# A change to a kernel

A Trainium2 kernel in raw Bass. Each change is traced through the code before it is run; then its result is given, and at the end why.

## The kernel

This version passes the check below. Parts that the changes do not touch are left out, as marked.

~~~python
from collections import namedtuple
from contextlib import ExitStack
import concourse.bass as bass
from concourse import mybir
F32 = mybir.dt.float32
BF16 = mybir.dt.bfloat16
I32 = mybir.dt.int32
U16 = mybir.dt.uint16
ALU = mybir.AluOpType
ACT = mybir.ActivationFunctionType
AX_X = mybir.AxisListType.X
P = 128
TOPK = 8
# ... lines 14 to 23 stand in the diff
def hold(eng, sem):
    eng.sem_inc(sem, 1)
class Chain:
    def __init__(self, eng, sem, held):
        self.eng, self.sem, self.held = eng, sem, held
        self.n, self.beside = 0, None
    def did(self, instruction):
        instruction.then_inc(self.sem, 1)
        self.n += 1
    def settle(self):
        if self.beside:
            self.beside()
        need(self.eng, self.sem, self.n)
# ... lines 37 to 39 left out
def gated_block(nc, x, ctx, attn_w, cols, wq, keys_t, table, last_row, wg_t, wu_t, wd_t,
                consts, iota8, CG, out):
    B, _, D = x.shape
    HEADS = keys_t.shape[1] // 2
    NH2 = 2 * HEADS
    KN = wq.shape[0]
    NKEYS = keys_t.shape[2]
# ... lines 47 to 79 stand in the diff
        def bank(name):
            return stack.enter_context(nc.psum_tensor(name, [P, 512], F32))
        def sem(name):
            return stack.enter_context(nc.semaphore(name))
        attn_sb = sb("attn_sb", [P, 4, P])
        wzt_sb = sb("wzt_sb", [P, P])
        cols_sb = sb("cols_sb", [P, 4])
        gains = sb("gains", [P, 2])
        gain_gamma = sb("gain_gamma", [P, 1])
        gain_beta = sb("gain_beta", [P, 1])
        wk_sb = sb("wk_sb", [P, KT, NH2 * NKEYS])
        wg_sb = sb("wg_sb", [P, KT, INTER])
        wu_sb = sb("wu_sb", [P, KT, INTER])
        wd_sb = sb("wd_sb", [P, PARTS, D])
        consts_sb = sb("consts_sb", [P, 2, P])
        iota_sb = sb("iota_sb", [P, TOPK], U16)
        ident = consts_sb[:, 0, :]
        group_mean = consts_sb[:, 1, :]
        wp_attn, wg_attn, wt_attn, wz_attn = (attn_sb[:, k, :] for k in range(4))
        last_sb = sb("last_sb", [P, 2 * D])
# ... lines 100 to 117 stand in the diff
        sc = sb("sc", [P, 32])
        top = sb("top", [P, NH2, TOPK])
        top_ix = sb("top_ix", [P, NH2, TOPK], U16)
        pair_sum = sb("pair_sum", [P, HEADS, TOPK, TOPK])
        best = sb("best", [P, HEADS, TOPK])
        best_ix = sb("best_ix", [P, SLOTS], U16)
# ... lines 124 to 127 left out
        picked = sb("picked", [P, NH2 * TOPK, TOPK], BF16)
        key_no = sb("key_no", [P, NH2 * TOPK])
        prob = sb("prob", [P, SLOTS])
        clamped = sb("clamped", [P, SLOTS])
        exp_sum = sb("exp_sum", [P, HEADS])
        exp_inv = sb("exp_inv", [P, HEADS])
# ... lines 134 to 150 stand in the diff
        cols_loaded = sem("cols_loaded")
        keys_loaded = sem("keys_loaded")
        last_loaded = sem("last_loaded")
        mlp_loaded = sem("mlp_loaded")
        consts_loaded = sem("consts_loaded")
        stored = [sem("stored0"), sem("stored1")]
        gains_ready = sem("gains_ready")
        setup_dve = sem("setup_dve")
        wzt_ps_ready = sem("wzt_ps_ready")
        wzt_ready = sem("wzt_ready")
        wk_ps_ready = sem("wk_ps_ready")
        wk_ready = sem("wk_ready")
        attn_steps = sem("attn_steps")
        ffn_steps = sem("ffn_steps")
        dve_held = sem("dve_held")
        pool_held = sem("pool_held")
# ... lines 167 to 173 stand in the diff
        xc_used = sem("xc_used")
        affine_ready = sem("affine_ready")
# ... lines 176 to 183 stand in the diff
        gathered = [sem(f"gathered{g}") for g in range(RING)]
        dots_ready = sem("dots_ready")
        silu_ready = sem("silu_ready")
        w_ready = sem("w_ready")
# ... lines 188 to 207 stand in the diff
                need(sp, xc_used, i - 1)
                sp.dma_start(x_sb[:, i % 2, :], x[i, :, :]).then_inc(x_loaded[i % 2], 16)
                sp.dma_start(ctx_sb[:, i % 2, :], ctx[i, :, :]).then_inc(x_loaded[i % 2], 16)
            def store(i):
                sp.wait_ge(finished, i + 1)
                sp.dma_start(out[i, :, :], x1_of(i)).then_inc(stored[i % 2], 16)
            load(0)
            sp.dma_start(attn_sb[:, :, :], attn_w).then_inc(attn_loaded, 16)
            sp.dma_start(keys_sb, keys_t).then_inc(keys_loaded, 16)
            sp.dma_start(wq_sb, wq).then_inc(keys_loaded, 16)
            load(1)
            sp.dma_start(wg_sb[:, :, :], wg_t).then_inc(mlp_loaded, 16)
# ... lines 220 to 232 stand in the diff
        def _(pool):
            for g in range(RING):
                pool.memset(rows[:, GS * g:GS * (g + 1), :], 0.0).then_inc(rows_cleared, 1)
            pool.wait_ge(rows_cleared, RING)
            for c in range(B):
                pool.wait_ge(idx_ready, c + 1)
                for g in range(GROUPS):
                    n = GROUPS * c + g
                    need(pool, rows_used, n - RING + 1)
                    hold(pool, pool_held)
                    for j in range(GS):
                        pool.indirect_dma_start(
                            rows[:, GS * (n % RING) + j, :], None, table,
                            bass.IndirectOffsetOnAxis(ap=idx[:, c % 2, GS * g + j:GS * g + j + 1], axis=0),
                            bounds_check=LAST - 1, oob_is_err=False).then_inc(gathered[n % RING], 16)
        @block.vector
        def _(dve):
            attn_chain = Chain(dve, attn_steps, dve_held)
# ... lines 251 to 260 left out
            def normed(chain, src, k):
                mean, half_var = mv[:, k, 0:1], sc[:, 8 * k:8 * k + 1]
                rstd = sc[:, 8 * k + 1:8 * k + 2]
# ... lines 264 to 272 left out
            sum_g, mean_g = sc[:, 16:17], sc[:, 17:18]
            dm, q_var, half_att2, half_var_x, rs_x = (sc[:, k:k + 1] for k in range(18, 23))
            scale_x, shift_x = sc[:, 23:24], sc[:, 24:25]
            def norm_x(i):
                dve.wait_ge(x_loaded[i % 2], 32 * (i // 2 + 1))
                mean, rstd = normed(attn_chain, x_sb[:, i % 2, :], 0)
# ... lines 279 to 298 stand in the diff
                dve.scalar_tensor_tensor(out=q_var, in0=dm, scalar=dm, in1=var_c, op0=ALU.mult,
                                         op1=ALU.add).then_inc(q_ready, 1)
                k = (ATT_SCALE * CG) ** 2 / 2
                attn_chain.did(dve.tensor_scalar(half_att2, sum_g, sum_g, k, ALU.mult, ALU.mult))
# ... lines 303 to 309 stand in the diff
                dve.wait_ge(affine_ready, i + 1)
                attn_chain.did(dve.scalar_tensor_tensor(out=shift_x, in0=scale_x, scalar=mean_g, in1=gain_beta[:, :],
                                                        op0=ALU.mult, op1=ALU.subtract))
            def residual(i):
                dve.wait_ge(att_ready, i + 1)
                dve.wait_ge(xc_used, i + 1)
# ... lines 316 to 342 stand in the diff
                    top[:, 0:HEADS, :].unsqueeze(3).broadcast_to([P, HEADS, TOPK, TOPK]),
                    top[:, HEADS:NH2, :].unsqueeze(2).broadcast_to([P, HEADS, TOPK, TOPK]), ALU.add))
                ffn_chain.settle_apart()
                sums = pair_sum[:, :, :, :].rearrange("p h a b -> p h (a b)")
                for hd in range(HEADS):
                    made = dve.max(best[:, hd, :], sums[:, hd, :])
                ffn_chain.did(made)
                ffn_chain.settle_apart()
                for hd in range(HEADS):
                    made = dve.max_index(best_ix[:, TOPK * hd:TOPK * (hd + 1)], best[:, hd, :], sums[:, hd, :])
                ffn_chain.did(made)
                dve.tensor_tensor(shifted[:, :, :], best[:, :, :], best[:, :, 0:1].broadcast_to([P, HEADS, TOPK]),
                                  ALU.subtract).then_inc(shift_ready, 1)
            def decode(i):
                ffn_chain.settle()
                ffn_chain.did(dve.tensor_scalar(rank[:, 0:SLOTS], best_ix[:, :], 3, None, ALU.logical_shift_right))
                ffn_chain.did(dve.tensor_scalar(rank[:, SLOTS:2 * SLOTS], best_ix[:, :], TOPK - 1, None, ALU.bitwise_and))
                ffn_chain.settle()
                ffn_chain.did(dve.tensor_tensor(onehot[:, :, :],
                                            rank[:, :].unsqueeze(2).broadcast_to([P, NH2 * TOPK, TOPK]),
# ... lines 363 to 369 stand in the diff
                                            ALU.mult))
                ffn_chain.settle()
                ffn_chain.did(dve.tensor_reduce(key_no[:, :], picked[:, :, :], AX_X, ALU.add))
                ffn_chain.settle()
                dve.scalar_tensor_tensor(out=idx[:, i % 2, :], in0=key_no[:, 0:SLOTS], scalar=float(NKEYS),
                                         in1=key_no[:, SLOTS:2 * SLOTS], op0=ALU.mult, op1=ALU.add).then_inc(idx_ready, 1)
            def shares(i):
# ... lines 377 to 391 left out
                ffn_chain.settle()
            def dot(c, s):
                n = GROUPS * c + s // GS
                if s % GS == 0:
                    need(dve, dots_ready, n)
# ... lines 397 to 404 stand in the diff
                c, g = divmod(n, GROUPS)
# ... lines 406 to 521 stand in the diff
            def silu_dots(n):
# ... lines 523 to 529 stand in the diff
                need(act, rows_used, n + 1 - DIAGS)
                for j in range(0 if g == 0 else 1, GS + 1):
                    made = act.activation(diag[:, n % DIAGS, j - 1, :] if j else diag_last[:, :], ident, ACT.Copy,
                                          scale=w[:, c % 2, GS * g + j:GS * g + j + 1])
# ... lines 534 to 645 stand in the diff
                    place = NH2 * kt + ph
                    made = pe.matmul(wk_banks[place // 4][:, NKEYS * (place % 4):NKEYS * (place % 4 + 1)],
# ... lines 648 to 688 stand in the diff
    from concourse import mybir as _mybir
    from concourse.bass_utils import run_bass_kernel_spmd
    a = {k: np.asarray(v) for k, v in inputs.items()}
# ... lines 692 to 695 left out
    kt = d // c
# ... lines 697 to 730 left out
~~~

## The check

Each version is built for the chip and then run in the instruction-level simulator with its race detector on. The run must end, and the outputs must be finite and agree with the reference within bounds. A version can fail by a data race, a semaphore race, a deadlock, NaN or inf, wrong values, a read of memory that it has not written, or a refusal by the build. The simulator fills memory that was never written with NaN and refuses most reads of bytes that still belong to an earlier tile.

## Change 1, to the kernel above

~~~diff
--- before.py
+++ after.py
@@ -14,10 +14,14 @@
 EPS = 1e-5
 ATT_SCALE = 0.125
 MINUS_GUESS = float(0x5F3759DF - (1 << 22) - (1 << 31))
-BATCH = 4
-NORM_X, PRODUCTS, SUMS, MEANS, VAR, AFFINE, RESIDUAL = range(1, 8)
-NORM_H, TURN, SIMS, TOPS, PAIRS, DECODE, SHARES = 0, 0, 1, 2, 3, 4, 5
-ADD_EXPERTS = 2
+PAIR = 2
+NORM_X, GZ, PRODUCT, COPY_GZ, SUMS, MEANS, SPREAD, VAR, AFFINE, SCALE_Z, RESIDUAL = (
+    -28, -28, -26, -26, -24, -23, -21, -21, -19, -18, -17)
+NORM_H, TURN, COPY_HT, SIMS, TOPS, PAIRS, EXPS, DECODE, SHARES = -15, -14, -12, (-11, -10), (-9, -8), -6, -5, -5, -2
+SILU, WEIGH, DIAG, EXPERTS = 1, 1, 2, 3
+UP, UP_SILU, GATE = (-1, 4, 7, 12), 2, 2
+DOWN, FINISH = (16, 20), (18, 22)
+FOLD = -22
 def need(eng, sem, value):
     if value > 0:
         eng.wait_ge(sem, value)
@@ -47,33 +51,44 @@
     INTER = wg_t.shape[2]
     KT = D // P
     PARTS = INTER // P
+    FILLS = len(UP)
     SLOTS = HEADS * TOPK
     GS = 4
     GROUPS = SLOTS // GS
     EXPERTS = table.shape[0]
     LAST = EXPERTS - 1
-    RING = 8
-    DIAGS = 3
-    X1S = 12
-    BATCHES = B // BATCH
-    assert GROUPS == PARTS == 8 and B % BATCH == 0
-    up_at, down_at = {}, {}
-    for b in range(BATCHES):
-        begin = GROUPS * (BATCH * b + 2) + 2
-        for q in range(PARTS):
-            up_at[begin + (4 * q if b + 1 < BATCHES else 3 * q // 2)] = b, q
-        for t in range(BATCH):
-            down_at[GROUPS * (BATCH * b + 6) + 1 + 2 * t if b + 1 < BATCHES else GROUPS * B - 2 + t] = BATCH * b + t
-    assert len(up_at) == BATCHES * PARTS and len(down_at) == B
+    RING = 12
+    DIAGS = 4
+    X1S = 6
+    HS = 3
+    SUMS_AT_ONCE = 2
+    PAIRS_OF = B // PAIR
+    assert GROUPS == PARTS == 8 and B % PAIR == 0 and FILLS * PAIR == PARTS
+    BEGIN, END = NORM_X, GROUPS * B + FINISH[1] + 1
+    def tile_at(t, place):
+        i, rest = divmod(t - place, GROUPS)
+        return i if rest == 0 and 0 <= i < B else None
+    def part_at(t, later):
+        for q in range(FILLS):
+            b, rest = divmod(t - UP[q] - later, GROUPS * PAIR)
+            if rest == 0 and 0 <= b < PAIRS_OF:
+                return b, q
+        return None
+    def end_at(t, places):
+        for k in range(PAIR):
+            b, rest = divmod(t - places[k], GROUPS * PAIR)
+            if rest == 0 and 0 <= b < PAIRS_OF:
+                return PAIR * b + k
+        return None
+    def group_at(t, later):
+        return t - later if 0 <= t - later < GROUPS * B else None
     a_fill = {}
-    for seg in range(GROUPS * B):
-        if seg == 0:
-            a_fill["turn", 0] = len(a_fill)
-        if seg % GROUPS == TURN and seg // GROUPS + 1 < B:
-            a_fill["turn", seg // GROUPS + 1] = len(a_fill)
-        if seg in up_at:
-            a_fill["gate", up_at[seg]] = len(a_fill)
-    assert len(a_fill) == B + BATCHES * PARTS
+    for t in range(BEGIN, END):
+        if part_at(t, 0) is not None:
+            a_fill["gate", part_at(t, 0)] = len(a_fill)
+        if tile_at(t, TURN) is not None:
+            a_fill["turn", tile_at(t, TURN)] = len(a_fill)
+    assert len(a_fill) == B + FILLS * PAIRS_OF
     with ExitStack() as stack:
         def sb(name, shape, dt=F32):
             return stack.enter_context(nc.sbuf_tensor(name, shape, dt))
@@ -100,18 +115,19 @@
         x_sb = sb("x_sb", [P, 2, D])
         ctx_sb = sb("ctx_sb", [P, 2, D])
         x1 = sb("x1", [P, X1S, D])
-        h = sb("h", [P, 2, D])
-        ht = sb("ht", [P, 2, KT, BATCH * P])
+        h = sb("h", [P, HS, D])
+        ht = sb("ht", [P, 2, KT, PAIR * P])
         idx = sb("idx", [P, 2, SLOTS], I32)
         pv = sb("pv", [P, 2, SLOTS + 1])
-        dots = sb("dots", [P, 2, SLOTS + 1])
+        dots = sb("dots", [P, HS, SLOTS + 1])
         silu = sb("silu", [P, 2, SLOTS + 1])
         w = sb("w", [P, 2, SLOTS + 1])
         xn = sb("xn", [P, D])
-        g_copy = sb("g_copy", [P, D])
-        y_sb = sb("y_sb", [P, D])
+        gz_copy = sb("gz_copy", [P, 2, 2 * D])
+        y_sb = sb("y_sb", [P, 2, D])
         att_out = sb("att_out", [P, D])
-        products = sb("products", [P, GS, D])
+        products = sb("products", [P, GS, D], BF16)
+        last_product = sb("last_product", [P, D], BF16)
         bn = sb("bn", [P, 3, 6])
         mv = sb("mv", [P, 2, 2])
         rowstats = sb("rowstats", [P, 3])
@@ -134,17 +150,16 @@
         rows = sb("rows", [P, RING * GS, 2 * D])
         diag = sb("diag", [P, DIAGS, GS, P])
         diag_last = sb("diag_last", [P, P])
-        mlp_m = sb("mlp_m", [P, 2 * PARTS, BATCH * P])
-        wq_sb = mlp_m[0:KN, 0:NH2 * D // (BATCH * P), :].rearrange("p a b -> p (a b)").rearrange("p (a b) -> p a b", b=D)
-        keys_sb = mlp_m[0:KN, PARTS:PARTS + NH2 * NKEYS // (BATCH * P), :].rearrange("p a b -> p (a b)").rearrange(
+        mlp_m = sb("mlp_m", [P, 2, PARTS, PAIR * P])
+        wq_sb = mlp_m[0:KN, 0, :, :].rearrange("p a b -> p (a b)").rearrange("p (a b) -> p a b", b=D)
+        keys_sb = mlp_m[0:KN, 1, 0:NH2 * NKEYS // (PAIR * P), :].rearrange("p a b -> p (a b)").rearrange(
             "p (a b) -> p a b", b=NKEYS)
         ps_p = bank("ps_p")
         ps_gz = bank("ps_gz")
         ps_sim = [bank("ps_sim0"), bank("ps_sim1")]
         ps_a = bank("ps_a")
         ps_u = bank("ps_u")
-        ps_g = bank("ps_g")
-        ps_m = bank("ps_m")
+        ps_sum = [bank("ps_sum0"), bank("ps_sum1")]
         STAT = D
         x_loaded = [sem("x_loaded0"), sem("x_loaded1")]
         attn_loaded = sem("attn_loaded")
@@ -167,7 +182,7 @@
         xn_ready = sem("xn_ready")
         gz_ready = sem("gz_ready")
         p_ready = sem("p_ready")
-        g_copied = sem("g_copied")
+        gz_copied = sem("gz_copied")
         stats_ready = sem("stats_ready")
         avg_ready = sem("avg_ready")
         q_ready = sem("q_ready")
@@ -176,8 +191,8 @@
         att_ready = sem("att_ready")
         x1_ready = sem("x1_ready")
         h_ready = sem("h_ready")
-        s_ready = sem("s_ready")
-        s_taken = sem("s_taken")
+        s_ready = [sem("s_ready0"), sem("s_ready1")]
+        s_taken = [sem("s_taken0"), sem("s_taken1")]
         idx_ready = sem("idx_ready")
         shift_ready = sem("shift_ready")
         exp_ready = sem("exp_ready")
@@ -188,20 +203,21 @@
         diag_ready = sem("diag_ready")
         rows_cleared = sem("rows_cleared")
         rows_used = sem("rows_used")
-        experts_added = sem("experts_added")
         a_ready = sem("a_ready")
         a_taken = sem("a_taken")
         u_ready = sem("u_ready")
         u_taken = sem("u_taken")
-        m_ready = sem("m_ready")
+        down_ready = sem("down_ready")
         finished = sem("finished")
         block = stack.enter_context(nc.Block())
         def x1_of(i):
             return x1[:, i % X1S, :]
-        def ht_of(i):
-            return ht[:, i // BATCH % 2, :, P * (i % BATCH):P * (i % BATCH + 1)]
+        def sum_of(i):
+            return ps_sum[i % SUMS_AT_ONCE][:, 0:D]
+        def stat_of(a, b):
+            return ps_p[:, STAT + a:STAT + b]
         def mlp_part(b, q):
-            return mlp_m[:, PARTS * (b % 2) + q, :]
+            return mlp_m[:, b % 2, 2 * q:2 * q + 2, :].rearrange("p a b -> p (a b)")
         @block.sync
         def _(sp):
             def load(i):
@@ -220,13 +236,13 @@
             sp.dma_start(wu_sb[:, :, :], wu_t).then_inc(mlp_loaded, 16)
             sp.dma_start(wd_sb[:, :, :], wd_t).then_inc(mlp_loaded, 16)
             sp.dma_start(last_sb[:, :], last_row).then_inc(last_loaded, 16)
-            load(2)
-            load(3)
-            for seg in range(GROUPS * (B + 1)):
-                if seg % GROUPS == SUMS and seg // GROUPS + 4 < B:
-                    load(seg // GROUPS + 4)
-                if seg - 1 in down_at:
-                    store(down_at[seg - 1])
+            for t in range(BEGIN, END + 2):
+                i = tile_at(t, SUMS)
+                if i is not None and i + 2 < B:
+                    load(i + 2)
+                i = end_at(t, FINISH)
+                if i is not None:
+                    store(i)
             for k in range(2):
                 sp.wait_ge(stored[k], 16 * (B // 2))
         @block.gpsimd
@@ -279,20 +295,22 @@
                 need(dve, p_ready, i)
                 dve.tensor_scalar(xn[:, :], x_sb[:, i % 2, :], mean, rstd, ALU.subtract, ALU.mult).then_inc(xn_ready, 1)
             def z_stats(i):
-                dve.wait_ge(g_copied, i + 1)
-                attn_chain.did(dve.bn_stats(bn[:, 2, :], ps_gz[:, D:2 * D]))
-                need(dve, x1_ready, i)
-                dve.scalar_tensor_tensor(out=y_sb[:, :], in0=ctx_sb[:, i % 2, :], scalar=gains[:, 0:1],
+                dve.wait_ge(gz_copied, i + 1)
+                attn_chain.did(dve.bn_stats(bn[:, 2, :], gz_copy[:, i % 2, D:2 * D]))
+                need(dve, x1_ready, i - 1)
+                dve.scalar_tensor_tensor(out=y_sb[:, i % 2, :], in0=ctx_sb[:, i % 2, :], scalar=gains[:, 0:1],
                                          in1=x_sb[:, i % 2, :], op0=ALU.mult, op1=ALU.add).then_inc(xc_used, 1)
                 attn_chain.settle_apart()
+                need(dve, avg_ready, 2 * i - 1)
                 dve.bn_aggr(rowstats[:, 1:3], bn[:, 2, :]).then_inc(stats_ready, 1)
             def pg_sums(i):
                 dve.wait_ge(p_ready, i + 1)
-                dve.tensor_tensor_reduce(g_copy[:, :], ps_p[:, 0:D], g_copy[:, :], 1.0, 0.0, ALU.mult, ALU.add,
+                g = gz_copy[:, i % 2, 0:D]
+                dve.tensor_tensor_reduce(g, ps_p[:, 0:D], g, 1.0, 0.0, ALU.mult, ALU.add,
                                          rowstats[:, 0:1]).then_inc(stats_ready, 1)
             def spread_stats(i):
                 dve.wait_ge(avg_ready, 2 * i + 1)
-                attn_chain.did(dve.tensor_copy(sc[:, 16:18], ps_p[:, STAT:STAT + 2]))
+                attn_chain.did(dve.tensor_copy(sc[:, 16:18], stat_of(0, 2)))
                 attn_chain.settle()
                 attn_chain.did(dve.tensor_scalar(dm, mean_c, mean_g, None, ALU.subtract))
                 attn_chain.settle()
@@ -303,7 +321,7 @@
             def affine(i):
                 dve.wait_ge(avg_ready, 2 * i + 2)
                 attn_chain.settle()
-                attn_chain.did(dve.tensor_scalar(half_var_x, ps_p[:, STAT + 2:STAT + 3], half_att2, EPS / 2, ALU.mult, ALU.add))
+                attn_chain.did(dve.tensor_scalar(half_var_x, stat_of(2, 3), half_att2, EPS / 2, ALU.mult, ALU.add))
                 attn_chain.settle()
                 rsqrt(attn_chain, half_var_x, rs_x, sc[:, 25:26])
                 dve.tensor_scalar(scale_x, rs_x, sum_g, gain_gamma[:, :], ALU.mult, ALU.mult).then_inc(affine_ready, 1)
@@ -316,27 +334,27 @@
                 if i >= X1S:
                     dve.wait_ge(stored[i % 2], 16 * ((i - X1S) // 2 + 1))
                 attn_chain.settle()
-                dve.scalar_tensor_tensor(out=x1_of(i), in0=y_sb[:, :], scalar=shift_x,
+                dve.scalar_tensor_tensor(out=x1_of(i), in0=y_sb[:, i % 2, :], scalar=shift_x,
                                          in1=att_out[:, :], op0=ALU.subtract, op1=ALU.add).then_inc(x1_ready, 1)
             def norm_h(i):
                 dve.wait_ge(x1_ready, i + 1)
                 mean, rstd = normed(ffn_chain, x1_of(i), 1)
-                dve.tensor_scalar(h[:, i % 2, :], x1_of(i), mean, rstd, ALU.subtract, ALU.mult).then_inc(h_ready, 1)
+                dve.tensor_scalar(h[:, i % HS, :], x1_of(i), mean, rstd, ALU.subtract, ALU.mult).then_inc(h_ready, 1)
                 dve.wait_ge(h_ready, i + 1)
-                ffn_chain.did(dve.tensor_tensor_reduce(products[:, 0, :], h[:, i % 2, :], last_sb[:, 0:D], 1.0, 0.0, ALU.mult,
-                                                       ALU.add, dots[:, i % 2, 0:1]))
+                ffn_chain.did(dve.tensor_tensor_reduce(last_product[:, :], h[:, i % HS, :], last_sb[:, 0:D], 1.0, 0.0, ALU.mult,
+                                                       ALU.add, dots[:, i % HS, 0:1]))
             def sim(ph):
                 return ps_sim[ph // HEADS][:, NKEYS * (ph % HEADS):NKEYS * (ph % HEADS + 1)]
-            def key_tops(i):
-                dve.wait_ge(s_ready, i + 1)
+            def key_tops(i, f):
+                dve.wait_ge(s_ready[f], i + 1)
                 hold(dve, dve_held)
-                for ph in range(NH2):
+                for ph in range(HEADS * f, HEADS * (f + 1)):
                     made = dve.max(top[:, ph, :], sim(ph))
                 ffn_chain.did(made)
                 ffn_chain.settle_apart()
-                for ph in range(NH2):
+                for ph in range(HEADS * f, HEADS * (f + 1)):
                     made = dve.max_index(top_ix[:, ph, :], top[:, ph, :], sim(ph))
-                made.then_inc(s_taken, 1)
+                made.then_inc(s_taken[f], 1)
             def pair_tops(i):
                 ffn_chain.did(dve.tensor_tensor(
                     pair_sum[:, :, :, :],
@@ -363,7 +381,8 @@
                                             iota_sb[:, :].unsqueeze(1).broadcast_to([P, NH2 * TOPK, TOPK]),
                                             ALU.is_equal))
                 ffn_chain.settle()
-                dve.wait_ge(s_taken, i + 1)
+                dve.wait_ge(s_taken[0], i + 1)
+                dve.wait_ge(s_taken[1], i + 1)
                 ffn_chain.did(dve.tensor_tensor(picked[:, :, :].rearrange("p (f k) a -> p f k a", k=TOPK),
                                             onehot[:, :, :].rearrange("p (f k) a -> p f k a", k=TOPK),
                                             top_ix[:, :, :].unsqueeze(2).broadcast_to([P, NH2, TOPK, TOPK]),
@@ -397,8 +416,8 @@
                     if s == 0:
                         dve.wait_ge(ffn_steps, ffn_chain.n)
                     dve.wait_ge(gathered[n % RING], 16 * GS * (n // RING + 1))
-                made = dve.tensor_tensor_reduce(products[:, s % GS, :], h[:, c % 2, :], rows[:, GS * (n % RING) + s % GS, 0:D],
-                                                1.0, 0.0, ALU.mult, ALU.add, dots[:, c % 2, 1 + s:2 + s])
+                made = dve.tensor_tensor_reduce(products[:, s % GS, :], h[:, c % HS, :], rows[:, GS * (n % RING) + s % GS, 0:D],
+                                                1.0, 0.0, ALU.mult, ALU.add, dots[:, c % HS, 1 + s:2 + s])
                 if s % GS == GS - 1:
                     made.then_inc(dots_ready, 1)
             def weigh(n):
@@ -406,116 +425,103 @@
                 a, b = (0 if g == 0 else 1 + GS * g), 1 + GS * (g + 1)
                 dve.wait_ge(silu_ready, n + 1)
                 dve.tensor_tensor(w[:, c % 2, a:b], silu[:, c % 2, a:b], pv[:, c % 2, a:b], ALU.mult).then_inc(w_ready, 1)
-            def add_experts(i):
-                dve.wait_ge(rows_used, GROUPS * (i + 1))
-                dve.scalar_tensor_tensor(out=x1_of(i), in0=ps_g[:, 0:D], scalar=gains[:, 1:2], in1=x1_of(i),
-                                         op0=ALU.mult, op1=ALU.add).then_inc(experts_added, 1)
             def gate(b, q):
-                dve.wait_ge(u_ready, PARTS * b + q + 1)
+                dve.wait_ge(u_ready, FILLS * b + q + 1)
                 dve.wait_ge(a_taken, a_fill["gate", (b, q)] + 1)
                 dve.tensor_tensor(mlp_part(b, q), mlp_part(b, q), ps_u[:, :], ALU.mult).then_inc(u_taken, 1)
-            def add_mlp(i):
-                dve.wait_ge(m_ready, i + 1)
-                dve.wait_ge(experts_added, i + 1)
-                dve.scalar_tensor_tensor(out=x1_of(i), in0=ps_m[:, 0:D], scalar=gains[:, 1:2], in1=x1_of(i),
+            def finish(i):
+                dve.wait_ge(rows_used, GROUPS * (i + 1))
+                dve.wait_ge(down_ready, i + 1)
+                dve.scalar_tensor_tensor(out=x1_of(i), in0=sum_of(i), scalar=gains[:, 1:2], in1=x1_of(i),
                                          op0=ALU.mult, op1=ALU.add).then_inc(finished, 1)
-            norm_x(0)
+            class Dots:
+                def __init__(self, n):
+                    self.n, self.s = n, GS if n is None else 0
+                def one(self):
+                    if self.s < GS:
+                        c, g = divmod(self.n, GROUPS)
+                        dot(c, GS * g + self.s)
+                        self.s += 1
+                def rest(self):
+                    while self.s < GS:
+                        self.one()
+                def beside(self, chain, part, *of):
+                    chain.beside = self.one
+                    part(*of)
+                    chain.beside = None
             dve.wait_ge(gains_ready, 1)
             dve.wait_ge(cols_loaded, 16)
             dve.tensor_scalar(gain_gamma[:, :], cols_sb[:, 0:1], gains[:, 0:1], ATT_SCALE * CG, ALU.mult,
                               ALU.mult).then_inc(setup_dve, 1)
             dve.tensor_scalar(gain_beta[:, :], cols_sb[:, 1:2], gains[:, 0:1], None, ALU.mult).then_inc(setup_dve, 1)
             dve.wait_ge(setup_dve, 2)
-            z_stats(0)
-            pg_sums(0)
-            spread_stats(0)
-            affine(0)
-            dve.wait_ge(last_loaded, 16)
-            residual(0)
-            norm_h(0)
-            key_tops(0)
-            pair_tops(0)
-            dve.wait_ge(consts_loaded, 32)
-            decode(0)
-            shares(0)
-            norm_x(1)
-            z_stats(1)
-            pg_sums(1)
-            spread_stats(1)
-            affine(1)
-            residual(1)
-            class Dots:
-                def __init__(self, c):
-                    self.c, self.s = c, 0
-                def until(self, end):
-                    while self.c < B and self.s < end:
-                        dot(self.c, self.s)
-                        n = GROUPS * self.c + self.s // GS - 1
-                        if self.s % GS == 0 and n >= 0:
-                            weigh(n)
-                        self.s += 1
-                def beside(self, chain, part, i, end):
-                    chain.beside = lambda: self.until(min(self.s + 1, end))
-                    part(i)
-                    chain.beside = None
-            def window(win):
-                n, m = win + 1, win + 2
-                dots_c = Dots(win)
-                for seg in range(GROUPS):
-                    end = GS * (seg + 1)
-                    at = GROUPS * win + seg
-                    if seg == RESIDUAL and m < B:
-                        residual(m)
-                    if seg == NORM_H and n < B:
-                        norm_h(n)
-                    if seg == ADD_EXPERTS and win > 0:
-                        add_experts(win - 1)
-                    if seg == TOPS and n < B:
-                        key_tops(n)
-                    if seg == PAIRS and n < B:
-                        dots_c.beside(ffn_chain, pair_tops, n, end)
-                    if seg == DECODE and n < B:
-                        dots_c.beside(ffn_chain, decode, n, end)
-                    if seg == SHARES and n < B:
-                        dots_c.beside(ffn_chain, shares, n, end)
-                    if seg == NORM_X and m < B:
-                        dots_c.beside(attn_chain, norm_x, m, end)
-                    if seg == SUMS and m < B:
-                        z_stats(m)
-                        pg_sums(m)
-                    if seg == MEANS and m < B:
-                        dots_c.until(end - 2)
-                        spread_stats(m)
-                    if seg == AFFINE and m < B:
-                        dots_c.beside(attn_chain, affine, m, end)
-                    if at - 1 in up_at:
-                        dots_c.until(end - 2)
-                        gate(*up_at[at - 1])
-                    if win == B and seg == 0:
-                        weigh(GROUPS * B - 1)
-                    if at - 1 in down_at:
-                        dots_c.until(end - 1)
-                        add_mlp(down_at[at - 1])
-                    dots_c.until(end)
-            for win in range(B + 1):
-                window(win)
+            for t in range(BEGIN, END):
+                of_group = Dots(group_at(t, 0))
+                i = tile_at(t, SPREAD)
+                if i is not None:
+                    of_group.beside(attn_chain, spread_stats, i)
+                i = tile_at(t, RESIDUAL)
+                if i is not None:
+                    residual(i)
+                i = tile_at(t, NORM_H)
+                if i is not None:
+                    if i == 0:
+                        dve.wait_ge(last_loaded, 16)
+                    of_group.beside(ffn_chain, norm_h, i)
+                i = end_at(t, FINISH)
+                if i is not None:
+                    finish(i)
+                for f in range(2):
+                    i = tile_at(t, TOPS[f])
+                    if i is not None:
+                        key_tops(i, f)
+                i = tile_at(t, PAIRS)
+                if i is not None:
+                    of_group.beside(ffn_chain, pair_tops, i)
+                i = tile_at(t, DECODE)
+                if i is not None:
+                    if i == 0:
+                        dve.wait_ge(consts_loaded, 32)
+                    of_group.beside(ffn_chain, decode, i)
+                i = tile_at(t, SHARES)
+                if i is not None:
+                    of_group.beside(ffn_chain, shares, i)
+                i = tile_at(t, NORM_X)
+                if i is not None:
+                    of_group.beside(attn_chain, norm_x, i)
+                i = tile_at(t, SUMS)
+                if i is not None:
+                    z_stats(i)
+                    pg_sums(i)
+                i = tile_at(t, AFFINE)
+                if i is not None:
+                    of_group.beside(attn_chain, affine, i)
+                of_group.rest()
+                part = part_at(t, GATE)
+                if part is not None:
+                    gate(*part)
+                n = group_at(t, WEIGH)
+                if n is not None:
+                    weigh(n)
         @block.scalar
         def _(act):
             act.dma_start(cols_sb[:, :], cols).then_inc(cols_loaded, 16)
             act.dma_start(consts_sb[:, :, :], consts).then_inc(consts_loaded, 16)
             act.dma_start(iota_sb[:, :], iota8).then_inc(consts_loaded, 16)
-            def copy_g(i):
+            def copy_gz(i):
                 act.wait_ge(gz_ready, i + 1)
-                need(act, stats_ready, 2 * i)
-                act.activation(g_copy[:, :], ps_gz[:, 0:D], ACT.Copy).then_inc(g_copied, 1)
+                need(act, stats_ready, 2 * i - 2)
+                need(act, att_ready, i - 1)
+                act.activation(gz_copy[:, i % 2, :], ps_gz[:, :], ACT.Copy).then_inc(gz_copied, 1)
             def scale_z(i):
                 act.wait_ge(affine_ready, i + 1)
                 need(act, x1_ready, i)
-                act.activation(att_out[:, :], ps_gz[:, D:2 * D], ACT.Copy, scale=sc[:, 23:24]).then_inc(att_ready, 1)
+                act.activation(att_out[:, :], gz_copy[:, i % 2, D:2 * D], ACT.Copy, scale=sc[:, 23:24]).then_inc(att_ready, 1)
             def copy_ht(i):
                 act.wait_ge(a_ready, a_fill["turn", i] + 1)
-                need(act, u_ready, PARTS * (i // BATCH - 1))
-                act.activation(ht_of(i), ps_a[:, 0:D].rearrange("p (k t) -> p k t", k=KT), ACT.Copy).then_inc(a_taken, 1)
+                need(act, u_ready, FILLS * (i // PAIR - 1))
+                act.activation(ht[:, i // PAIR % 2, :, P * (i % PAIR):P * (i % PAIR + 1)],
+                               ps_a[:, 0:D].rearrange("p (k t) -> p k t", k=KT), ACT.Copy).then_inc(a_taken, 1)
             def exps(i):
                 act.wait_ge(shift_ready, i + 1)
                 act.activation(expo[:, :, :], shifted[:, :, :], ACT.Exp).then_inc(exp_ready, 1)
@@ -523,7 +529,7 @@
                 c, g = divmod(n, GROUPS)
                 a, b = (0 if g == 0 else 1 + GS * g), 1 + GS * (g + 1)
                 act.wait_ge(dots_ready, n + 1)
-                act.activation(silu[:, c % 2, a:b], dots[:, c % 2, a:b], ACT.Silu).then_inc(silu_ready, 1)
+                act.activation(silu[:, c % 2, a:b], dots[:, c % HS, a:b], ACT.Silu).then_inc(silu_ready, 1)
             def diags(n):
                 c, g = divmod(n, GROUPS)
                 act.wait_ge(w_ready, n + 1)
@@ -534,112 +540,104 @@
                 made.then_inc(diag_ready, 1)
             def silu_gate(b, q):
                 act.wait_ge(a_ready, a_fill["gate", (b, q)] + 1)
-                need(act, m_ready, BATCH * (b - 1))
+                need(act, down_ready, PAIR * (b - 1))
                 act.activation(mlp_part(b, q), ps_a[:, :], ACT.Silu).then_inc(a_taken, 1)
-            act.wait_ge(cols_loaded, 16)
-            act.activation(gains[:, :], cols_sb[:, 2:4], ACT.Tanh).then_inc(gains_ready, 1)
-            act.wait_ge(wzt_ps_ready, 1)
-            act.activation(wzt_sb[:, :], ps_g[:, 0:P], ACT.Copy).then_inc(wzt_ready, 1)
-            copy_g(0)
             wk_flat = wk_sb[:, :, :].rearrange("p k n -> p (k n)")
             def copy_wk(q, src):
                 act.wait_ge(wk_ps_ready, q + 1)
                 act.activation(wk_flat[:, 512 * q:512 * (q + 1)], src[:, :], ACT.Copy).then_inc(wk_ready, 1)
-            copy_wk(0, ps_sim[0])
-            scale_z(0)
-            copy_wk(1, ps_sim[1])
-            copy_wk(2, ps_a)
-            copy_wk(3, ps_u)
-            copy_ht(0)
-            exps(0)
+            act.wait_ge(cols_loaded, 16)
+            act.activation(gains[:, :], cols_sb[:, 2:4], ACT.Tanh).then_inc(gains_ready, 1)
+            act.wait_ge(wzt_ps_ready, 1)
+            act.activation(wzt_sb[:, :], ps_sum[0][:, 0:P], ACT.Copy).then_inc(wzt_ready, 1)
             act.wait_ge(consts_loaded, 32)
-            copy_g(1)
-            scale_z(1)
-            for at in range(GROUPS * B + GROUPS):
-                win, seg = divmod(at, GROUPS)
-                n, m = win + 1, win + 2
-                if at - 1 in up_at:
-                    silu_gate(*up_at[at - 1])
-                if seg == DECODE and n < B:
-                    exps(n)
-                if seg == TURN and n < B:
-                    copy_ht(n)
-                if seg == PRODUCTS and m < B:
-                    copy_g(m)
-                if at < GROUPS * B:
-                    silu_dots(at)
-                if 0 < at <= GROUPS * B:
-                    diags(at - 1)
-                if seg == AFFINE and m < B:
-                    scale_z(m)
+            for t in range(BEGIN, END):
+                n = group_at(t, DIAG)
+                if n is not None:
+                    diags(n)
+                part = part_at(t, UP_SILU)
+                if part is not None:
+                    silu_gate(*part)
+                n = group_at(t, SILU)
+                if n is not None:
+                    silu_dots(n)
+                i = tile_at(t, EXPS)
+                if i is not None:
+                    exps(i)
+                i = tile_at(t, SCALE_Z)
+                if i is not None:
+                    scale_z(i)
+                i = tile_at(t, COPY_GZ)
+                if i is not None:
+                    copy_gz(i)
+                i = tile_at(t, COPY_HT)
+                if i is not None:
+                    copy_ht(i)
+                if t == FOLD + 2:
+                    for q, src in enumerate((ps_sim[0], ps_sim[1], ps_a, ps_u)):
+                        copy_wk(q, src)
         @block.tensor
         def _(pe):
             def attn_gz(i):
                 pe.wait_ge(x_loaded[i % 2], 32 * (i // 2 + 1))
-                need(pe, att_ready, i)
+                need(pe, gz_copied, i)
                 pe.matmul(ps_gz[:, 0:D], wg_attn, ctx_sb[:, i % 2, :], start=True, stop=True)
                 pe.matmul(ps_gz[:, D:2 * D], wzt_sb[:, :], ctx_sb[:, i % 2, :], start=True,
                           stop=True).then_inc(gz_ready, 1)
             def attn_p(i):
                 pe.wait_ge(xn_ready, i + 1)
+                need(pe, affine_ready, i)
                 pe.matmul(ps_p[:, 0:D], wp_attn, xn[:, :], start=True, stop=True).then_inc(p_ready, 1)
             def group_means(i):
                 pe.wait_ge(stats_ready, 2 * i + 2)
-                pe.matmul(ps_p[:, STAT:STAT + 2], group_mean, rowstats[:, 0:2], start=True,
-                          stop=True).then_inc(avg_ready, 1)
+                pe.matmul(stat_of(0, 2), group_mean, rowstats[:, 0:2], start=True, stop=True).then_inc(avg_ready, 1)
             def group_var(i):
                 pe.wait_ge(q_ready, i + 1)
-                pe.matmul(ps_p[:, STAT + 2:STAT + 3], group_mean, sc[:, 19:20], start=True,
-                          stop=True).then_inc(avg_ready, 1)
+                pe.matmul(stat_of(2, 3), group_mean, sc[:, 19:20], start=True, stop=True).then_inc(avg_ready, 1)
             def turn_h(i):
                 pe.wait_ge(h_ready, i + 1)
                 need(pe, a_taken, a_fill["turn", i])
                 for kt in range(KT):
-                    made = pe.transpose(ps_a[:, P * kt:P * (kt + 1)], h[:, i % 2, P * kt:P * (kt + 1)], ident)
+                    made = pe.transpose(ps_a[:, P * kt:P * (kt + 1)], h[:, i % HS, P * kt:P * (kt + 1)], ident)
                 made.then_inc(a_ready, 1)
-            def sims(i):
+            def sims(i, f):
                 pe.wait_ge(a_taken, a_fill["turn", i] + 1)
-                need(pe, s_taken, i)
-                for f in range(2):
-                    for kt in range(KT):
-                        made = pe.matmul(ps_sim[f][:, :], ht_of(i)[:, kt, :], wk_sb[:, kt, 512 * f:512 * (f + 1)],
-                                         start=(kt == 0), stop=(kt == KT - 1))
-                made.then_inc(s_ready, 1)
+                need(pe, s_taken[f], i)
+                at = P * (i % PAIR)
+                for kt in range(KT):
+                    made = pe.matmul(ps_sim[f][:, :], ht[:, i // PAIR % 2, kt, at:at + P], wk_sb[:, kt, 512 * f:512 * (f + 1)],
+                                     start=(kt == 0), stop=(kt == KT - 1))
+                made.then_inc(s_ready[f], 1)
             def mlp_up(b, q):
-                need(pe, a_taken, a_fill["gate", (b, q)])
-                for kt in range(KT):
-                    made = pe.matmul(ps_a[:, :], wg_sb[:, kt, P * q:P * (q + 1)], ht[:, b % 2, kt, :],
-                                     start=(kt == 0), stop=(kt == KT - 1))
-                made.then_inc(a_ready, 1)
-                need(pe, u_taken, PARTS * b + q)
-                for kt in range(KT):
-                    made = pe.matmul(ps_u[:, :], wu_sb[:, kt, P * q:P * (q + 1)], ht[:, b % 2, kt, :],
-                                     start=(kt == 0), stop=(kt == KT - 1))
-                made.then_inc(u_ready, 1)
+                pe.wait_ge(a_taken, a_fill["turn", PAIR * b + PAIR - 1] + 1)
+                for of, ready, taken, before, weights_ in (
+                        (ps_a, a_ready, a_taken, a_fill["gate", (b, q)], wg_sb),
+                        (ps_u, u_ready, u_taken, FILLS * b + q, wu_sb)):
+                    need(pe, taken, before)
+                    for k in range(2):
+                        part = 2 * q + k
+                        for kt in range(KT):
+                            made = pe.matmul(of[:, PAIR * P * k:PAIR * P * (k + 1)], weights_[:, kt, P * part:P * (part + 1)],
+                                             ht[:, b % 2, kt, :], start=(kt == 0), stop=(kt == KT - 1))
+                    made.then_inc(ready, 1)
             def mlp_down(i):
-                b, t = divmod(i, BATCH)
-                pe.wait_ge(u_taken, PARTS * (b + 1))
-                need(pe, finished, i)
-                for q in range(PARTS):
-                    made = pe.matmul(ps_m[:, 0:D], mlp_part(b, q)[:, P * t:P * (t + 1)], wd_sb[:, q, :],
-                                     start=(q == 0), stop=(q == PARTS - 1))
-                made.then_inc(m_ready, 1)
+                b, k = divmod(i, PAIR)
+                pe.wait_ge(u_taken, FILLS * (b + 1))
+                for part in range(PARTS):
+                    made = pe.matmul(sum_of(i), mlp_m[:, b % 2, part, P * k:P * (k + 1)], wd_sb[:, part, :],
+                                     start=False, stop=(part == PARTS - 1))
+                made.then_inc(down_ready, 1)
             def experts(n):
                 c, g = divmod(n, GROUPS)
                 pe.wait_ge(diag_ready, n + 1)
                 if g == 0:
-                    need(pe, experts_added, c)
+                    need(pe, finished, c - SUMS_AT_ONCE + 1)
                 for j in range(0 if g == 0 else 1, GS + 1):
                     s = GS * g + j
                     up = last_sb[:, D:2 * D] if s == 0 else rows[:, GS * (n % RING) + j - 1, D:2 * D]
-                    made = pe.matmul(ps_g[:, 0:D], diag[:, n % DIAGS, j - 1, :] if j else diag_last[:, :], up,
-                                     start=(s == 0), stop=(s == SLOTS))
+                    made = pe.matmul(sum_of(c), diag[:, n % DIAGS, j - 1, :] if j else diag_last[:, :], up,
+                                     start=(s == 0), stop=False)
                 made.then_inc(rows_used, 1)
-            pe.wait_ge(attn_loaded, 16)
-            pe.matmul(ps_g[:, 0:P], wt_attn, wz_attn, start=True, stop=True).then_inc(wzt_ps_ready, 1)
-            pe.wait_ge(wzt_ready, 1)
-            attn_gz(0)
-            attn_p(0)
             wk_banks = (ps_sim[0], ps_sim[1], ps_a, ps_u)
             def fold_keys(kt):
                 for ph in range(NH2):
@@ -648,41 +646,48 @@
                                      wq_sb[:, ph, P * kt:P * (kt + 1)], keys_sb[:, ph, :], start=True, stop=True)
                     if place % 4 == 3:
                         made.then_inc(wk_ps_ready, 1)
-            pe.wait_ge(consts_loaded, 32)
-            group_means(0)
-            group_var(0)
-            pe.wait_ge(keys_loaded, 32)
-            fold_keys(0)
-            pe.wait_ge(affine_ready, 1)
-            fold_keys(1)
-            pe.wait_ge(wk_ready, 4)
-            turn_h(0)
-            sims(0)
-            attn_gz(1)
-            attn_p(1)
-            group_means(1)
-            group_var(1)
-            pe.wait_ge(mlp_loaded, 48)
-            for at in range(GROUPS * B + GROUPS):
-                win, seg = divmod(at, GROUPS)
-                n, m = win + 1, win + 2
-                if seg == SIMS and n < B:
-                    sims(n)
-                if 2 <= at < GROUPS * B + 2:
-                    experts(at - 2)
-                if seg == TURN and n < B:
-                    turn_h(n)
-                if seg == PRODUCTS and m < B:
-                    attn_gz(m)
-                    attn_p(m)
-                if seg == MEANS and m < B:
-                    group_means(m)
-                if seg == VAR and m < B:
-                    group_var(m)
-                if at in up_at:
-                    mlp_up(*up_at[at])
-                if at in down_at:
-                    mlp_down(down_at[at])
+            pe.wait_ge(attn_loaded, 16)
+            pe.matmul(ps_sum[0][:, 0:P], wt_attn, wz_attn, start=True, stop=True).then_inc(wzt_ps_ready, 1)
+            pe.wait_ge(wzt_ready, 1)
+            for t in range(BEGIN, END):
+                for f in range(2):
+                    i = tile_at(t, SIMS[f])
+                    if i is not None:
+                        if i == 0 and f == 0:
+                            pe.wait_ge(wk_ready, 4)
+                        sims(i, f)
+                n = group_at(t, EXPERTS)
+                if n is not None:
+                    experts(n)
+                i = tile_at(t, GZ)
+                if i is not None:
+                    attn_gz(i)
+                i = end_at(t, DOWN)
+                if i is not None:
+                    mlp_down(i)
+                part = part_at(t, 0)
+                if part is not None:
+                    if part == (0, 0):
+                        pe.wait_ge(mlp_loaded, 48)
+                    mlp_up(*part)
+                i = tile_at(t, TURN)
+                if i is not None:
+                    turn_h(i)
+                i = tile_at(t, PRODUCT)
+                if i is not None:
+                    attn_p(i)
+                i = tile_at(t, MEANS)
+                if i is not None:
+                    if i == 0:
+                        pe.wait_ge(consts_loaded, 32)
+                    group_means(i)
+                i = tile_at(t, VAR)
+                if i is not None:
+                    group_var(i)
+                if t == FOLD:
+                    pe.wait_ge(keys_loaded, 32)
+                    for kt in range(KT):
+                        fold_keys(kt)
 def kernel(**inputs):
     import numpy as np
     import concourse.bacc as bacc
~~~

### Trace

1. Hunks, in order.
- Constants: the place names are replaced by slot offsets (`NORM_X` … `SHARES`, `SILU, WEIGH, DIAG, EXPERTS = 1, 1, 2, 3`, `UP`, `DOWN`, `FINISH`, `FOLD`).
- Shapes and schedule: `RING` 8→12, `DIAGS` 3→4, `X1S` 12→6, new `HS` = 3; `tile_at`, `part_at`, `end_at`, `group_at`; `a_fill` recounted.
- Buffers: `h`, `dots` three slots; `gz_copy`, `y_sb` two; `products` BF16; `last_product`; `mlp_m` and its aliases `wq_sb`, `keys_sb`; banks `ps_sum` replace `ps_g`, `ps_m`.
- Semaphores: `gz_copied`, paired `s_ready`/`s_taken`, `down_ready`; `experts_added`, `m_ready` removed.
- Sync: loads and stores follow slots.
- Vector: waits move, `finish` replaces two adds, one loop over t.
- Scalar: `copy_gz`, `scale_z`, `silu_gate`, one loop.
- Tensor: `sims` split, `mlp_down` accumulates onto the experts' bank, one loop.

2. Sizes. `wk_flat` is four times 512 and `ps_gz` holds 2D = 512, so D = 256, KT = 2, INTER = 1024; GROUPS = 8 and GS = 4 give SLOTS = 32, HEADS = 4, NKEYS = 128. `rows` grows by 16 × 2048 bytes = 32 KiB; `mlp_m` shrinks by 16 KiB, `x1` by 6, `ht` by 4; `gz_copy`, `y_sb`, `diag`, `h` add about 7. The printed buffers total roughly 192 KiB against the ≈208 KiB usable that the Trainium skill's SBUF page gives. Banks: `ps_p`, `ps_gz`, two sims, `ps_a`, `ps_u`, two sums make eight of eight. Space fits.

3. Does `gz_copy` get overwritten early? `copy_gz(i)` waits `stats_ready` 2i−2 and `att_ready` i−1, so for i = 2 both sums and the scaling of tile 0 are done. `ps_gz` is now read by the copy alone, and `need(pe, gz_copied, i)` covers it. TensorE's read of `rowstats` is covered by `need(dve, avg_ready, 2 * i - 1)`.

4. `turn_h(0)` runs at t = −14, but `wk_ready` is awaited only by `sims(0, 0)` at −11. Can the transpose hit `ps_a` while `copy_wk(2, ps_a)` reads it? `h_ready` 1 needs `x1_ready` 1, which needs `att_ready` 1 from `scale_z(0)` at −18, issued on ScalarE after the copies at −20. The Trainium skill's PSUM page calls that queue strict FIFO, so the copy precedes.

5. `ps_a` fills: gates at 16b + (−1, 4, 7, 12), turns at 16b + 2 and 10 modulo 16. ScalarE empties two slots after each, in the same order, so `a_fill` counts agree. `h` with three slots: `norm_h(i)` at 8i−15 runs beside dots of tile i−2, and slot i−3 finished its dots at 8i−17. Both hold.

6. The accumulation in `ps_sum`: the intended slots put experts of tile 0 at t = 3..10 and `mlp_down(0)` at 16; experts of tile 1 at 11..18 and its down at 20. The first has `start=(s == 0)`, so `start=False` in down would add properly. This depends on experts being issued at n + 3, so the name that supplies the 3 needs tracing.

7. Which `EXPERTS` does `n = group_at(t, EXPERTS)` read? The module line sets `EXPERTS` to 3. The context lines in the second hunk, inside `gated_block`, keep `EXPERTS = table.shape[0]` and `LAST = EXPERTS - 1`. The tensor body is a function nested in `gated_block`, so the enclosing local hides the module constant. The argument is therefore the number of table rows, not 3.

8. How large is that? Row numbers are `key_no * NKEYS + key_no`, up to 128 × 128 − 1 = 16383, and `bounds_check=LAST - 1` leaves the last row apart, so a table that holds them all would have about 16385 rows. `group_at` returns None unless `0 <= t - later`. The loop ends at END = 8B + 23. Reaching t = 16385 would take B above 2000, and even then group 0 would be issued thousands of slots late. With any plausible B, `experts(n)` is never issued for any n.

9. Who else raises `rows_used`? Only `made.then_inc(rows_used, 1)` in `experts`; so it stays 0. Waits on it:
- `diags(n)`: `need(act, rows_used, n + 1 - DIAGS)`; n = 0..3 need nothing, n = 4 needs 1, at ScalarE t = 6.
- Pool: n = 12 needs 1.
- `finish(0)`: needs 8.

10. Following the first stop. ScalarE at t = 6 begins with `diags(4)` and stands there for ever. The `silu_gate(0, 1)` of t = 6 stands behind it. VectorE at t = 6 issues dots of group 6, then `gate(0, 1)` waits `a_taken` for that fill, which never comes. TensorE goes on until `mlp_up(0, 2)` at t = 7 needs the same fill taken, or an earlier wait stops it. `u_taken` remains at 1, so `mlp_down(0)`, which waits for 4, never accumulates onto an unprepared bank. Sync waits in `store(0)` for `finished` 1, or in a load before it. Nothing can free ScalarE.

11. Could other place names be hidden likewise? The printed locals are `PARTS`, `FILLS`, `SLOTS`, `GROUPS`, `RING`, `DIAGS`, `PAIRS_OF`, `SUMS_AT_ONCE`, `HS` and such; `DIAG`, `PAIRS`, `SUMS`, `SHARES` differ from them. Only `EXPERTS` collides. The old code used no module `EXPERTS` (it had `ADD_EXPERTS`), so the clash is new.

12. Does anything fail earlier? Before t = 6 the front-end chains of steps 3 to 5 are ordered. The `stored[i % 2]` wait with two stores in flight matters at `residual(7)`, t = 39, at the earliest, past the stop. BF16 `products` keep an FP32 `dots` accumulator; the Trainium skill does not say that the build refuses it. The helper lines of `Chain` and `normed` that are left out cannot raise `rows_used`.

13. Forecast: the hang is certain on every schedule, since a wait for `rows_used` ≥ 1 has no instruction that increments it. A build refusal over something unseen is a remote alternative. The run should stop with ScalarE held at `diags(4)`.

Verdict before the run: it deadlocks (chance of passing: 2 in 100).

### Result

The version deadlocked.

~~~text
DeadlockException: Deadlock detected!
simulate(): machine quiescent with 48 timeline(s) still parked — deadlock:
  core 0 I-11279: parked on SemWait { wait: SyncWait { sync_type: semaphore, id: 156, ant_name: Some("rows_used"), wait_mode: sem_ge_imm, wait_value: Some(1), wait_reg: None }, receive_overhead_ns: 8 }
  core 0 I-13979: parked on SemWait { wait: SyncWait { sync_type: semaphore, id: 158, ant_name: Some("a_taken"), wait_mode: sem_ge_imm, wait_value: Some(5), wait_reg: None }, receive_overhead_ns: 29 }
[cut]
~~~

## Trying a fix

Steps 7 to 10 found this: the local `EXPERTS = table.shape[0]` hides the place 3, so `experts` never runs. The message's `rows_used` >= 1 is `diags(4)`; `a_taken` >= 5 is `mlp_up(0, 2)`. The rest is cut. Renaming the new place leaves the table's count intact.

~~~diff
--- before.py
+++ after.py
@@ -19,5 +19,5 @@
     -28, -28, -26, -26, -24, -23, -21, -21, -19, -18, -17)
 NORM_H, TURN, COPY_HT, SIMS, TOPS, PAIRS, EXPS, DECODE, SHARES = -15, -14, -12, (-11, -10), (-9, -8), -6, -5, -5, -2
-SILU, WEIGH, DIAG, EXPERTS = 1, 1, 2, 3
+SILU, WEIGH, DIAG, ADD_EXPERTS = 1, 1, 2, 3
 UP, UP_SILU, GATE = (-1, 4, 7, 12), 2, 2
 DOWN, FINISH = (16, 20), (18, 22)
@@ -657,5 +657,5 @@
                             pe.wait_ge(wk_ready, 4)
                         sims(i, f)
-                n = group_at(t, EXPERTS)
+                n = group_at(t, ADD_EXPERTS)
                 if n is not None:
                     experts(n)
~~~

`experts(0)` is now issued at t = 3, before `diags(4)` at t = 6, and each `mlp_down` follows the eight groups of its tile. Counts and space stay as they were. The remaining risk is in slots not yet run: from `residual(7)`, `stored[i % 2]` is awaited with two stores possibly in flight, which may be a semaphore race. The earlier version waited in the same form with `X1S` 12, which makes a pass more likely. Chance of passing: 76 in 100.

The patched version failed with a semaphore race.

~~~text
SemaphoreRace: DVE (I-10806) waits for semaphore $109 stored1 >= 208, which can be met by SP (I-204) (incremented it to 208) and also by SP (I-208) (incremented it to 224): on hardware the wait may pass after either.
~~~

### A second try, on top of the first

The deadlock is gone, so the first cause was right; a fault it hid now shows. With `X1S` = 6, `residual(31)` waits `stored1` >= 16 * (25 // 2 + 1) = 208. The 13th odd store, tile 25, brings 208; the 14th, tile 27, brings 224. `finish(27)` stands at t = 16 * 13 + 22 = 230 and `residual(31)` at 8 * 31 - 17 = 231, so both DMAs may be in flight: store 27's increments follow neither the wait nor store 25's increments. The change of `X1S` from 12 to 6 with the new `FINISH` places set this off. Each store must be counted apart. One semaphore per `x1` slot does that everywhere, since `finish(i)` follows `residual(i)`'s wait, and it keeps the sync queue free of added waits.

~~~diff
--- before.py
+++ after.py
@@ -169,5 +169,5 @@
         mlp_loaded = sem("mlp_loaded")
         consts_loaded = sem("consts_loaded")
-        stored = [sem("stored0"), sem("stored1")]
+        stored = [sem(f"stored{k}") for k in range(X1S)]
         gains_ready = sem("gains_ready")
         setup_dve = sem("setup_dve")
@@ -227,5 +227,5 @@
             def store(i):
                 sp.wait_ge(finished, i + 1)
-                sp.dma_start(out[i, :, :], x1_of(i)).then_inc(stored[i % 2], 16)
+                sp.dma_start(out[i, :, :], x1_of(i)).then_inc(stored[i % X1S], 16)
             load(0)
             sp.dma_start(attn_sb[:, :, :], attn_w).then_inc(attn_loaded, 16)
@@ -244,6 +244,6 @@
                 if i is not None:
                     store(i)
-            for k in range(2):
-                sp.wait_ge(stored[k], 16 * (B // 2))
+            for k in range(X1S):
+                need(sp, stored[k], 16 * len(range(k, B, X1S)))
         @block.gpsimd
         def _(pool):
@@ -333,5 +333,5 @@
                 dve.wait_ge(xc_used, i + 1)
                 if i >= X1S:
-                    dve.wait_ge(stored[i % 2], 16 * ((i - X1S) // 2 + 1))
+                    dve.wait_ge(stored[i % X1S], 16 * (i // X1S))
                 attn_chain.settle()
                 dve.scalar_tensor_tensor(out=x1_of(i), in0=y_sb[:, i % 2, :], scalar=shift_x,
~~~

`residual(31)` now waits `stored[1]` >= 80, met only by the stores of tiles 1, 7, 13, 19 and 25; the next store on that semaphore follows the wait through `finished`. Four more semaphores are taken, and the closing waits count every tile once. Store 25 precedes `residual(31)` in slots, so no new cycle arises. What remains is another race or wrong values that the first report hid. Chance of passing: 85 in 100.

The patched version passed the check.

The run confirms both repairs together; the patched version was not run on a chip. The last patch cures the race and costs four semaphores, with no overlap given up. "`rows_used` >= 1 is `diags(4)`" and "`a_taken` >= 5 is `mlp_up(0, 2)`" are too sure: Pool at n = 12 and `gate(0, 1)` make the same waits. "Each store must be counted apart" is false: a wait in `store` for the earlier stores of its parity would also order them. "It keeps the sync queue free of added waits" holds only for the loop of loads and stores: the closing waits on that queue grow from two to six. `X1S` was not tested alone.

## Why change 1 failed

For the deadlock the rule is Python scoping: a name assigned in an enclosing function hides the module's name from the functions nested in it. Before the change no schedule constant bore the name of a local of `gated_block`.

For the race the rule is about counts. A wait for at least a count proves which DMA has landed only if every increment that it does not count is ordered after the wait, or after the increments that it counts. Two stores of one parity shared a semaphore and met neither condition; with a semaphore for each slot of `x1`, the next store on it follows the wait.

On the deadlock, a chip would hang too, since no instruction raises the semaphore; the Trainium skill's page on hangs lists an unsatisfiable semaphore wait among the usual causes (not run).

The trace in hindsight. The forecast of a deadlock was right. Step 7 decided it, and step 9 found the sole increment. Recounted, the fills run turn 0, turn 1, gate (0, 0), turn 2, gate (0, 1), which fits step 10.

Step 8 guessed the table's row count from the key count, since no shape is printed. Step 10 left Sync between `store(0)` and a load. The race on tile 31 shows that B is at least 32, so `load(6)` comes first: it needs `xc_used` 5, and only four are made.

Step 12 named the wait that failed next, `stored[i % 2]` with two stores in flight, and set it aside as past the stop. The deadlock hid it: with `experts` issued again, the race on `stored1` was reported. The patched version gives each `x1` slot its own semaphore.

To carry over. When a change adds a module-level constant that a nested function reads, check that no enclosing function assigns the same name. When its value gates the issue of instructions, count the increments that vanish if none is issued. A doubt that lies past the first stop is still open: where a wait counts DMAs, check that no later DMA on its semaphore can be in flight, or order them.
